# A change to a kernel

A Trainium2 kernel in Tile. Each change is traced through the code before it is run; then its result is given, and at the end why.

## The inputs

From the reference program:

~~~python
kernel_name = 'mk_flamingo_gated_d2_seqx_r4_80f387'
~~~

The reference program's inputs, by name, type and shape:

~~~text
x: float32 [8, 112, 512]
ctx_2048: float32 [8, 375, 512]
g_xattn: float32 [2]
g_ffn: float32 [2]
L0_xattn_decay: float32 []
L0_xattn_W_in: float32 [512, 512]
L0_xattn_b_in: float32 [512]
L0_xattn_W_out: float32 [512, 512]
L0_xattn_b_out: float32 [512]
L0_xattn_gamma: float32 [512]
L0_xattn_beta: float32 [512]
L0_ffn_router_w: float32 [32, 512]
L0_ffn_gate_w: float32 [32, 192, 512]
L0_ffn_up_w: float32 [32, 192, 512]
L0_ffn_down_w: float32 [32, 512, 192]
L1_xattn_W_fc: float32 [512, 512]
L1_xattn_b_fc: float32 [512]
L1_xattn_W_q: float32 [512, 512]
L1_xattn_b_q: float32 [512]
L1_xattn_W_k: float32 [512, 512]
L1_xattn_b_k: float32 [512]
L1_xattn_W_v: float32 [512, 512, 1, 1]
L1_xattn_b_v: float32 [512]
L1_ffn_w_router: float32 [2, 512]
L1_ffn_w_fc: float32 [2, 2048, 512]
L1_ffn_w_proj: float32 [2, 512, 2048]
~~~

## The kernel

This version passes the check below. Parts that the changes do not touch are left out, as marked.

~~~python
from contextlib import ExitStack
import concourse.bass as bass
import concourse.tile as tile
from concourse import mybir
from concourse.masks import make_identity
from concourse._compat import with_exitstack
F32 = mybir.dt.float32
F32R = mybir.dt.float32r
BF16 = mybir.dt.bfloat16
I32 = mybir.dt.int32
U32 = mybir.dt.uint32
AF = mybir.ActivationFunctionType
ALU = mybir.AluOpType
AX = mybir.AxisListType
P = 128
B = 8
T = 112
NTOK = B * T
D = 512
C = 4
S = 375
SP = 376
KC = 125
E0 = 32
I0 = 192
TOPK = 4
NX = 8
NH = 16
DH = 32
HID = 2048
NHC = HID // P
CAP1 = 512
PACE = 1.4
LEAD = 16
EPS = 1e-5
WROW = 2560
AUX = D + 2
TABW = 256
NXALL = 27
OOB = 1 << 20
@with_exitstack
def kernel_body(
    ctx: ExitStack,
    tc: tile.TileContext,
    x: bass.AP,
    ctxT: bass.AP,
    scal: bass.AP,
    rows: bass.AP,
# ... lines 49 to 52 left out
    w_moe: bass.AP,
    w_fc: bass.AP,
    w_q: bass.AP,
    w_k: bass.AP,
    w_v: bass.AP,
    rt2: bass.AP,
    f_fc: bass.AP,
    f_pr: bass.AP,
    out: bass.AP,
):
    nc = tc.nc
    PSUM = bass.MemoryType.PSUM
    G = nc.gpsimd
    pinned = [False]
    class Engine:
        def __init__(self, e):
            self.e = e
        def __getattr__(self, name):
            f = getattr(self.e, name)
            def call(*a, **k):
                r = f(*a, **k)
                return tc.keep_in_program_order(r) if pinned[0] else r
            return call
    V, A, PE = Engine(nc.vector), Engine(nc.scalar), Engine(nc.tensor)
    const = ctx.enter_context(tc.tile_pool(name="const", bufs=1))
    arena_p = ctx.enter_context(tc.tile_pool(name="arena", bufs=1))
    sm = ctx.enter_context(tc.tile_pool(name="sm", bufs=3))
    ps_p = ctx.enter_context(tc.tile_pool(name="ps", bufs=1, space=PSUM))
    dram = ctx.enter_context(tc.tile_pool(name="dram", bufs=1, space=bass.MemoryType.DRAM))
    F_W, R_W = 17560, 32864
    arena_f = arena_p.tile([P, F_W], F32, name="arena_f")
    arena_r = arena_p.tile([P, R_W], F32R, name="arena_r")
    def reg(off, shape, dt=F32, parts=P):
        n = 1
        for d in shape:
            n *= d
        assert off + n <= (R_W if dt == F32R else F_W), (off, shape)
        v = (arena_r if dt == F32R else arena_f)[:parts, off : off + n]
        if dt == I32:
            v = v.bitcast(dt)
        if len(shape) == 2:
            v = v.rearrange("p (a b) -> p a b", b=shape[1])
        elif len(shape) == 3:
            v = v.rearrange("p (a b c) -> p a b c", b=shape[1], c=shape[2])
        return v
    class Ring:
        def __init__(self, off, n=1, words=0):
            self.at = list(off) if isinstance(off, (list, tuple)) else [off + i * words for i in range(n)]
            self.i = 0
        def next(self, shape, dt=F32, parts=P):
            o = self.at[self.i % len(self.at)]
            self.i += 1
            return reg(o, shape, dt, parts)
    banks = ps_p.tile([P, 8, 512], F32, name="banks")
    class Banks:
        def __init__(self, *at):
            self.at = at
            self.i = 0
        def next(self):
            k = self.at[self.i % len(self.at)]
            self.i += 1
            return banks[:, k, :] if isinstance(k, int) else banks[:, k[0] : k[1] + 1, :]
    def lo_of(lo, src, hi, eng=None):
        (eng or V).tensor_tensor(lo, src, hi.bitcast(F32), ALU.subtract)
    def mm3(o, ah, al, bh, bl, start, stop):
        PE.matmul(o, ah, bh, start=start, stop=False)
        PE.matmul(o, ah, bl, start=False, stop=False)
        PE.matmul(o, al, bh, start=False, stop=stop)
    def rsqrt(o, var, n, name):
        v = sm.tile([T, n], F32, tag="rs_v", name=f"rsv_{name}")
        V.tensor_scalar(v, var, EPS, None, ALU.add)
        yi = sm.tile([T, n], I32, tag="rs_i", name=f"rsi_{name}")
# ... lines 125 to 127 left out
        t = sm.tile([T, n], F32, tag="rs_t", name=f"rst_{name}")
        for it in range(3):
            V.tensor_tensor(t, y, y, ALU.mult)
            V.tensor_tensor(t, t, v, ALU.mult)
            dst = o if it == 2 else y
            V.scalar_tensor_tensor(dst, t, 1.5, y, ALU.add, ALU.mult)
    ident = const.tile([P, P], F32, name="ident")
    make_identity(nc, ident)
    ones_bf = const.tile([T, T], BF16, name="ones_bf")
    G.memset(ones_bf, 1.0)
    tri = const.tile([T, T], BF16, name="tri")
    G.memset(tri, 1.0)
    G.affine_select(tri, tri, pattern=[[1, T]], compare_op=ALU.is_gt, fill=0.0, base=0, channel_multiplier=-1)
    iota_e = const.tile([T, E0], F32, name="iota_e")
    G.iota(iota_e, pattern=[[1, E0]], base=0, channel_multiplier=0, allow_small_or_imprecise_dtypes=True)
    tok_id = const.tile([T, B], I32, name="tok_id")
    G.iota(tok_id, pattern=[[T, B]], base=0, channel_multiplier=1)
    tw = const.tile([T, B, TOPK, 2], F32, name="tw")
    G.tensor_copy(tw[:, :, 0, 0], tok_id)
    for k in range(1, TOPK):
        G.tensor_scalar(tw[:, :, k, 0], tw[:, :, 0, 0], -float(OOB), None, ALU.add)
    scal_t = const.tile([P, 5], F32, name="scal_t")
    nc.sync.dma_start(scal_t, scal.broadcast_to([P, 5]))
    cols_t = const.tile([P, 4, C], F32, name="cols_t")
    nc.sync.dma_start(cols_t, cols)
    wx = [reg(i * 2048, [C, D], F32R) for i in range(6)]
    stage = Ring(11160)
    def load_split(src, h, l, eng):
        r = stage.next([C, D])
        nc.sync.dma_start(r, src)
        for i in range(2):
            h_, l_, r_ = h[:, 2 * i : 2 * i + 2, :], l[:, 2 * i : 2 * i + 2, :], r[:, 2 * i : 2 * i + 2, :]
            A.copy(h_, r_)
            lo_of(l_, r_, h_, eng[i])
    k_d = dram.tile([B, C, 2, P, SP], F32R, name="k_d")
    v_d = dram.tile([B, KC, 3, D], F32, name="v_d")
    cf_r, sf_r, vo_r = Ring(8768), Ring(10272), Ring(10648)
    ch_r, cl_r = Ring(12288), Ring(13792)
    sh_r, sl_r = Ring([15296, 19808]), Ring([16800, 21312])
    kk_r = Ring(18304, 2, 752)
    MM, EV = "products", "the rest"
    ctx_banks = Banks(0, 1, 2, 3)
    class Stream:
        def __init__(self, ring):
            self.ring = ring
            self.late = None
        def product(self, piece, then):
            ps = self.ring.next()
            for c in range(C):
                yield MM
                piece(ps, c)
                if c == 1:
                    yield from self.flush()
            self.late = lambda: then(ps)
        def flush(self):
            if self.late:
                yield EV
                self.late()
                self.late = None
    def ctx_batch(b):
        st = Stream(ctx_banks)
        cf = cf_r.next([C, SP])
        nc.sync.dma_start(cf, ctxT[b])
        if b == 0:
            load_split(w_fc, wx[0], wx[1], (V, V))
        yield EV
        ch, cl = ch_r.next([C, SP], F32R), cl_r.next([C, SP], F32R)
        A.copy(ch, cf)
        lo_of(cl, cf, ch, V if b == 0 else G)
        sh, sl = sh_r.next([C, SP], F32R), sl_r.next([C, SP], F32R)
        def sup(o):
            def piece(ps, c):
                mm3(ps[:, :SP], wx[0][:, c, o * P : (o + 1) * P], wx[1][:, c, o * P : (o + 1) * P],
                    ch[:, c, :], cl[:, c, :], c == 0, c == C - 1)
            def then(ps):
                sf = sf_r.next([SP])
                A.activation(sf, ps[:, :SP], AF.Relu, bias=cols_t[:, 0, o : o + 1])
                V.tensor_copy(sh[:, o, :], sf)
                lo_of(sl[:, o, :], sf, sh[:, o, :], G)
            return st.product(piece, then)
        def key(o):
            def piece(ps, c):
                mm3(ps[:, :SP], wx[2][:, c, o * P : (o + 1) * P], wx[3][:, c, o * P : (o + 1) * P],
                    sh[:, c, :], sl[:, c, :], c == 0, c == C - 1)
            def then(ps):
                kk = kk_r.next([2, SP], F32R)
                bk = cols_t[:, 2, o : o + 1]
                A.activation(kk[:, 0, :], ps[:, :SP], AF.Identity, bias=bk)
                V.scalar_tensor_tensor(kk[:, 1, :], ps[:, :SP], bk, kk[:, 0, :].bitcast(F32), ALU.add, ALU.subtract)
                nc.sync.dma_start(k_d[b, o].rearrange("s p t -> p s t").bitcast(F32), kk.bitcast(F32))
            return st.product(piece, then)
        def value(j):
            def piece(ps, c):
                mm3(ps[:KC, :], sh[:, c, j * KC : (j + 1) * KC], sl[:, c, j * KC : (j + 1) * KC],
                    wx[4][:, c, :], wx[5][:, c, :], c == 0, c == C - 1)
            def then(ps):
                vo = vo_r.next([D], parts=KC)
                A.copy(vo, ps[:KC, :])
                nc.sync.dma_start(v_d[b, :, j, :], vo)
            return st.product(piece, then)
        for o in range(C):
            yield from sup(o)
        if b == 0:
            load_split(w_k, wx[2], wx[3], (G, V))
            load_split(w_v, wx[4], wx[5], (G, G))
        for o in range(C):
            yield from key(o)
        for j in range(3):
            yield from value(j)
        yield from st.flush()
    def run(*gens):
        for g_ in gens:
            for _ in g_:
                pass
    NPRE, NFIRST = 6, 3
    run(ctx_batch(0))
    tg = const.tile([P, 5], F32, name="tg")
    A.activation(tg[:, 0:4], scal_t[:, 0:4], AF.Tanh)
    A.activation(tg[:, 4:5], scal_t[:, 4:5], AF.Sigmoid)
    one = const.tile([P, 1], F32, name="one")
    V.memset(one, 1.0)
    scan = reg(17048, [S])
    V.tensor_tensor_scan(scan, tg[:, 4:5].broadcast_to([P, S]), one.broadcast_to([P, S]), 0.0, ALU.mult, ALU.add)
    V.tensor_scalar(scan, scan, 1.0 / S, None, ALU.mult)
    csum = const.tile([P, 1], F32, name="csum")
    V.tensor_reduce(csum, scan, AX.X, ALU.add)
    mT = const.tile([P, C, B], F32, name="mT")
    cm_r = Ring(0, 2, 1504)
    chain = Banks(4, 5, 6, 7)
    junk = banks[:, 7, :S]
    for b in range(B):
        cm = cm_r.next([C, SP])
        nc.sync.dma_start(cm, ctxT[b])
        for c in range(C):
            V.tensor_tensor_reduce(junk, cm[:, c, :S], scan, 1.0, 0.0, ALU.mult, ALU.add, mT[:, c, b : b + 1])
    w_in_t = reg(3008, [C, D])
    nc.sync.dma_start(w_in_t, w_in)
    w_out_t = reg(5056, [C, D])
    nc.sync.dma_start(w_out_t, w_out)
    x_t = []
    for b in range(B):
        t = reg(13464 + b * D, [D], parts=T)
        if b < B - 1:
            nc.sync.dma_start(t, x[b * T : (b + 1) * T])
        x_t.append(t)
    summ = reg(8256, [D], parts=B)
    nc.sync.dma_start(summ, rows[:, 3].broadcast_to([B, D]))
    gb_t = reg(7104, [2, D], parts=T)
    nc.sync.dma_start(gb_t, rows[:, 0:2].broadcast_to([T, 2, D]))
    wrt_t = reg(8128, [C, E0])
    nc.sync.dma_start(wrt_t, w_rt)
    bv_t = const.tile([T, D], F32, name="bv_t")
    nc.sync.dma_start(bv_t, rows[:, 2].broadcast_to([T, D]))
    ztab = reg(13208, [2, 64, 2])
    G.memset(ztab, 0.0)
    G.memset(ztab[:, 0, :, 0], float(OOB))
    tab_d = [dram.tile([P, TABW, 2], F32, name=f"tab_d{k}") for k in range(TOPK)]
    for k in range(TOPK):
        nc.sync.dma_start(
            tab_d[k].rearrange("p (r n) t -> p r (n t)", n=64),
            ztab[:, min(k, 1)].rearrange("p n t -> p (n t)").unsqueeze(1).broadcast_to([P, TABW // 64, 128]),
        )
    nc.sync.dma_start(x_t[B - 1], x[(B - 1) * T :])
    bsum = const.tile([P, C], F32, name="bsum")
    V.tensor_scalar(bsum, cols_t[:, 3, :], csum, None, ALU.mult)
    uT = const.tile([P, C, B], F32, name="uT")
    pu = chain.next()
    for o in range(C):
        for c in range(C):
            PE.matmul(pu[:, o * B : (o + 1) * B], w_in_t[:, c, o * P : (o + 1) * P], mT[:, c, :], start=c == 0, stop=c == C - 1)
    V.tensor_tensor(
        uT, pu[:, 0 : C * B].rearrange("p (o b) -> p o b", b=B), bsum.unsqueeze(2).broadcast_to([P, C, B]), ALU.add
    )
    pz = chain.next()
    for c in range(C):
        PE.matmul(pz[:B, :], uT[:, c, :], w_out_t[:, c, :], start=c == 0, stop=c == C - 1)
    V.tensor_tensor(summ, summ, pz[:B, :], ALU.add)
    G.tensor_scalar(gb_t, gb_t, tg[:T, 0:1], None, ALU.mult)
    G.tensor_scalar(bv_t, bv_t, tg[:T, 1:2], None, ALU.mult)
    xn_d = dram.tile([NTOK, D], F32, name="xn_d")
    x2_d = dram.tile([NTOK, D], F32, name="x2_d")
    y_r = Ring(0, 4, 512)
    xn_r = Ring(2048, 4, 512)
    xnT_r = Ring(4096, 2, 448)
    oh_r = Ring(4992, 2, 256)
    cum0 = const.tile([T, B + 1, E0], BF16, name="cum0")
    V.memset(cum0[:, 0, :], 0.0)
    def stats(src, mv, name):
        st = sm.tile([T, 6], F32, tag="st", name=f"st{name}")
        V.bn_stats(st, src)
        V.bn_aggr(mv, st)
    def scales(mv, n, name):
        rs = sm.tile([T, n], F32, tag="rs", name=f"rs{name}")
        rsqrt(rs, mv[:, :, 1], n, name)
        nm = sm.tile([T, n], F32, tag="nm", name=f"nm{name}")
        V.scalar_tensor_tensor(nm, mv[:, :, 0], -1.0, rs, ALU.mult, ALU.mult)
        return rs, nm
    def route(b0, n, pl):
        bs = slice(b0, b0 + n)
        o_ = 5504 + b0 // 2 % 2 * 80
        mx8, ix8 = reg(o_, [n, 8], parts=T), reg(o_ + 16, [n, 8], I32, parts=T).bitcast(U32)
        idf, wts, pos = [reg(o_ + 32 + 8 * i, [n, TOPK], parts=T) for i in range(3)]
        blk, adr = [reg(o_ + 56 + 8 * i, [n, TOPK], I32, parts=T) for i in range(2)]
        for i in range(n):
            V.max(mx8[:, i, :], pl[:, i, :])
            V.max_index(ix8[:, i, :], mx8[:, i, :], pl[:, i, :])
        V.tensor_copy(idf, ix8[:, :, 0:TOPK])
        oh = oh_r.next([n * TOPK, E0], parts=T)
        V.tensor_tensor(
            oh,
# ... lines 338 to 341 left out
        mask = sm.tile([T, n, E0], BF16, tag="mask", name=f"mask_{b0}")
# ... lines 343 to 348 left out
        PE.matmul(pp, ones_bf, cum0[:, bs, :].rearrange("p t e -> p (t e)"), start=False, stop=True)
        V.tensor_tensor(wts, mx8[:, :, 0:TOPK], mx8[:, :, 0:1].broadcast_to([T, n, TOPK]), ALU.subtract)
        A.activation(wts, wts, AF.Exp)
        oh4 = oh.rearrange("p (t k) e -> p t k e", k=TOPK)
# ... lines 353 to 360 left out
        ws = sm.tile([T, n], F32, tag="ws", name=f"ws_{b0}")
# ... lines 362 to 373 left out
    for g in range(2):
        mv = const.tile([T, 4, 2], F32, name=f"mva_{g}")
        for i in range(4):
            stats(x_t[4 * g + i], mv[:, i, :], f"a_{g}_{i}")
        rs = const.tile([T, 4], F32, name=f"rsa_{g}")
        rsqrt(rs, mv[:, :, 1], 4, f"a{g}")
        nm = const.tile([T, 4], F32, name=f"nma_{g}")
        V.scalar_tensor_tensor(nm, mv[:, :, 0], -1.0, rs, ALU.mult, ALU.mult)
        x_sc.append((rs, nm))
    for g in range(2):
        rs, nm = x_sc[g]
        mv2 = sm.tile([T, 4, 2], F32, tag="mv", name=f"mvb_{g}")
        pys = []
        for i in range(4):
            b = 4 * g + i
            y = y_r.next([D], parts=T)
            A.activation(y, x_t[b], AF.Identity, bias=nm[:, i : i + 1], scale=rs[:, i : i + 1])
            py = chain.next()[:T, :]
            PE.matmul(py, ident[:B, b : b + 1].broadcast_to([B, T]), summ, start=True, stop=False)
            PE.matmul(py, ident[:T, :T], y, start=False, stop=True)
            stats(py, mv2[:, i, :], f"b_{b}")
            G.tensor_tensor(x_t[b], x_t[b], gb_t[:, 1, :], ALU.add)
            pys.append(py)
        rs2, nm2 = scales(mv2, 4, f"b{g}")
        mv3 = sm.tile([T, 4, 2], F32, tag="mv", name=f"mvc_{g}")
        xns = []
        for i in range(4):
            b = 4 * g + i
            xn = xn_r.next([D], parts=T)
            A.activation(xn, pys[i], AF.Identity, bias=nm2[:, i : i + 1], scale=rs2[:, i : i + 1])
            (G if i % 2 == 0 else V).tensor_tensor(xn, xn, gb_t[:, 0, :], ALU.mult)
            V.tensor_tensor(x_t[b], x_t[b], xn, ALU.add)
            stats(x_t[b], mv3[:, i, :], f"c_{b}")
            xns.append(xn)
        rs3, nm3 = scales(mv3, 4, f"c{g}")
        for r in range(2):
            pl = None
            for i in range(2 * r, 2 * r + 2):
                b = 4 * g + i
                xn = xns[i]
                A.activation(xn, x_t[b], AF.Identity, bias=nm3[:, i : i + 1], scale=rs3[:, i : i + 1])
                nc.sync.dma_start(xn_d[b * T : (b + 1) * T], xn)
                nc.sync.dma_start(x2_d[b * T : (b + 1) * T], x_t[b])
                pt = chain.next()
                for c in range(C):
                    PE.transpose(pt[:, c * T : (c + 1) * T], xn[:, c * P : (c + 1) * P], ident[:T, :T])
                xnT = xnT_r.next([C * T])
                A.copy(xnT, pt[:, : C * T])
                if pl is None:
                    pl = chain.next()[:T, 0 : 2 * E0].rearrange("p (t e) -> p t e", e=E0)
                for c in range(C):
                    PE.matmul(pl[:, i % 2, :], xnT[:, c * T : (c + 1) * T], wrt_t[:, c, :], start=c == 0, stop=c == C - 1)
            route(4 * g + 2 * r, 2, pl)
    tabr = reg(13464, [TOPK, 2 * E0])
    for k in range(TOPK):
        nc.sync.dma_start(tabr[:, k, :], tab_d[k][:, 0:E0].rearrange("p n t -> p (n t)"))
    tab = const.tile([P, TABW, 2], F32, name="tab")
    sidx = const.tile([P, E0], I32, name="sidx")
    gidx = const.tile([P, E0], I32, name="gidx")
    def indices(t, si, gi):
        V.tensor_copy(si, t[:, :, 0])
        V.tensor_scalar(gi, t[:, :, 0], float(NTOK - 1), None, ALU.min)
    V.tensor_reduce(tab[:, 0:E0, :].rearrange("p n t -> p (n t)"), tabr.rearrange("p k n -> p n k"), AX.X, ALU.add)
    indices(tab[:, 0:E0, :], sidx, gidx)
    for b in range(1, NFIRST):
        run(ctx_batch(b))
    pcnt = chain.next()[:1, 0:E0]
    PE.matmul(pcnt, ones_bf[:, 0:1], cum0[:, B, :], start=True, stop=True)
    xbi = const.tile([1, E0], I32, name="xbi")
    V.tensor_scalar(xbi, pcnt, 1.0, -1.0, ALU.max, ALU.add)
    V.tensor_scalar(xbi, xbi, 7, None, ALU.arith_shift_right)
    xb = const.tile([1, E0], F32, name="xb")
    V.tensor_copy(xb, xbi)
    inc = const.tile([1, E0], F32, name="inc")
    V.tensor_tensor_scan(inc, one[0:1].broadcast_to([1, E0]), xb, 0.0, ALU.mult, ALU.add)
    le = reg(4096, [NXALL, E0], parts=1)
    V.tensor_tensor(
        le,
        inc.unsqueeze(1).broadcast_to([1, NXALL, E0]),
        iota_e[0:1, 0:NXALL].unsqueeze(2).broadcast_to([1, NXALL, E0]),
        ALU.is_le,
    )
    ex_f = const.tile([1, NXALL + 1], F32, name="ex_f")
    V.tensor_reduce(ex_f[:, 0:NXALL], le, AX.X, ALU.add)
    V.tensor_scalar(ex_f[:, NXALL : NXALL + 1], inc[:, E0 - 1 : E0], float(NX), -float(NX), ALU.max, ALU.add)
    cx_f = const.tile([1, NXALL], F32, name="cx_f")
    V.tensor_tensor(le, le, xb.unsqueeze(1).broadcast_to([1, NXALL, E0]), ALU.mult)
    V.tensor_reduce(cx_f, le, AX.X, ALU.add)
    V.tensor_tensor(cx_f, iota_e[0:1, 0:NXALL], cx_f, ALU.subtract)
    none = const.tile([1, NXALL], F32, name="none")
    V.tensor_scalar(none, ex_f[:, 0:NXALL], float(E0), 7.0, ALU.is_ge, ALU.mult)
# ... lines 465 to 468 left out
    eid = const.tile([1, NXALL + 1], I32, name="eid")
    V.tensor_copy(eid, ex_f)
    cid = const.tile([1, NXALL], I32, name="cid")
    V.tensor_copy(cid, cx_f)
    tabx = reg(13720, [TOPK, 2 * (TABW - E0)])
    for k in range(TOPK):
        nc.sync.dma_start(tabx[:, k, :], tab_d[k][:, E0:TABW].rearrange("p n t -> p (n t)"))
    V.tensor_reduce(tab[:, E0:TABW, :].rearrange("p n t -> p (n t)"), tabx.rearrange("p k n -> p n k"), AX.X, ALU.add)
    tx = const.tile([P, NX, 2], F32, name="tx")
    for i in range(NX):
        col = nc.vector.value_load(cid[0:1, i : i + 1], min_val=E0, max_val=TABW - 1)
        V.tensor_copy(tx[:, i : i + 1, :], tab[:, bass.ds(col, 1), :])
    sidx_x = const.tile([P, NX], I32, name="sidx_x")
    gidx_x = const.tile([P, NX], I32, name="gidx_x")
    indices(tx, sidx_x, gidx_x)
    raw_r = Ring([11160, 0, 1280, 2560, 3840, 12440, 13720, 15000, 16280])
    xg_r, sg_r, h_r, yo_r = Ring(5824, 2, 512), Ring(6848, 2, 192), Ring(7232, 2, 256), Ring(7744, 2, 512)
    ws_r = Ring(19808, 2, 5120)
    xh_r, xl_r = Ring(30048, 2, 512), Ring(31072, 2, 512)
    hh_r, hl_r = Ring(32096, 2, 256), Ring(32608, 2, 128)
    turn_banks, prod_banks = Banks(4, 5), Banks((0, 1), (2, 3))
    ctx_banks.at = (6, 7)
    sh_r.at, sl_r.at = [15296], [16800]
    def moe_block(blk, iv=None):
        ra, rb = raw_r.next([1280]), raw_r.next([1280])
        if iv is not None:
            rv = nc.sync.value_load(eid[0:1, bass.ds(iv + NX, 1)], min_val=0, max_val=E0 - 1)
            src = w_moe[bass.ds(rv, 1)].rearrange("o p w -> (o p) w")
            col = nc.vector.value_load(cid[0:1, bass.ds(iv + NX, 1)], min_val=E0, max_val=TABW - 1)
            tcol = const.tile([P, 1, 2], F32, name="tcol")
            V.tensor_copy(tcol, tab[:, bass.ds(col, 1), :])
            scol = const.tile([P, 1], I32, name="scol")
            gcol = const.tile([P, 1], I32, name="gcol")
            indices(tcol, scol, gcol)
            wcol = tcol[:, 0, 1:2]
        elif blk < E0:
            src = w_moe[blk]
            gcol, scol, wcol = gidx[:, blk : blk + 1], sidx[:, blk : blk + 1], tab[:, blk, 1:2]
        else:
            i = blk - E0
            rv = nc.sync.value_load(eid[0:1, i : i + 1], min_val=0, max_val=E0 - 1)
            src = w_moe[bass.ds(rv, 1)].rearrange("o p w -> (o p) w")
            gcol, scol, wcol = gidx_x[:, i : i + 1], sidx_x[:, i : i + 1], tx[:, i, 1:2]
        nc.sync.dma_start(ra, src[:, 0:1280])
        nc.sync.dma_start(rb, src[:, 1280:2560])
        ws = ws_r.next([5120], F32R)
        wh, wl = ws[:, 0:2560], ws[:, 2560:5120]
        A.copy(wh[:, 0:1280], ra)
        lo_of(wl[:, 0:1280], ra, wh[:, 0:1280])
        A.copy(wh[:, 1280:2560], rb)
        lo_of(wl[:, 1280:2048], rb[:, 0:768], wh[:, 1280:2048])
        lo_of(wl[:64, 2048:2560], rb[:64, 768:1280], wh[:64, 2048:2560], G)
        xg = xg_r.next([D])
        G.indirect_dma_start(
# ... lines 523 to 528 left out
        A.copy(xh, pt)
        lo_of(xl, pt, xh)
        pg = prod_banks.next()
        for c in range(C):
# ... lines 533 to 543 left out
        A.copy(hh, ph[:, : 2 * P])
        lo_of(hl, ph[:, 0:P], hh[:, 0:P])
        V.tensor_tensor(hh[64:128, P : 2 * P], ph[64:128, P : 2 * P], hh[64:128, P : 2 * P].bitcast(F32), ALU.subtract)
        py = pg[:, 1, :]
        mm3(py, hh[:, 0:P], hl, wh[:, 1536:2048], wl[:, 1536:2048], True, False)
# ... lines 549 to 551 left out
        A.activation(yo, py, AF.Copy, scale=wcol)
# ... lines 553 to 556 left out
    for blk in range(E0 + NX):
        moe_block(blk)
    for b in range(NFIRST, NPRE):
        run(ctx_batch(b))
    n_more = nc.values_load(eid[0:1, NXALL : NXALL + 1], min_val=0, max_val=NXALL - NX)
    with tc.For_i(0, n_more) as iv:
        moe_block("x", iv)
    NT4 = 4 * T
    n2_r = Ring(12580)
    xTh, xTl = reg(12288, [C, NT4], F32R), reg(14080, [C, NT4], F32R)
    rh, rl = reg(15872, [C, NT4], F32R), reg(17664, [C, NT4], F32R)
    for b in range(B):
        nc.sync.dma_start(x_t[b], x2_d[b * T : (b + 1) * T])
    def layernorm(xn, xt, name):
        st = sm.tile([T, 6], F32, tag="st", name=f"st{name}")
        V.bn_stats(st, xt)
        mv = sm.tile([T, 2], F32, tag="mv1", name=f"mv{name}")
        V.bn_aggr(mv, st)
        rs = sm.tile([T, 1], F32, tag="rs1", name=f"rs{name}")
        rsqrt(rs, mv[:, 1:2], 1, name)
        V.tensor_scalar(xn, xt, mv[:, 0:1], rs, ALU.subtract, ALU.mult)
    q_d = dram.tile([B, 2, P, C * T], F32R, name="q_d")
    wq = [reg(27904, [C, D], F32R), reg(29952, [C, D], F32R)]
    refT = reg(10788, [C, NT4])
    ref_banks = Banks(4, 5, 6, 7)
    SC = DH ** -0.5
    bq_t = const.tile([P, C], F32, name="bq_t")
    def ref_q(g):
        st = Stream(ref_banks)
        if g == 0:
            stage = reg(3072, [C, D])
            nc.sync.dma_start(stage, w_q)
            A.activation(stage, stage, AF.Copy, scale=-SC)
            V.tensor_scalar(bq_t, cols_t[:, 1, :], -SC, None, ALU.mult)
            A.copy(wq[0], stage)
            lo_of(wq[1], stage, wq[0])
        for i in range(4):
            yield EV
            b = 4 * g + i
            xn = n2_r.next([D], parts=T)
            layernorm(xn, x_t[b], f"n2_{b}")
            yield MM
            pt = ref_banks.next()
            for c in range(C):
                PE.transpose(pt[:, c * T : (c + 1) * T], xn[:, c * P : (c + 1) * P], ident[:T, :T])
            yield EV
            ptv = pt[:, : C * T].rearrange("p (c t) -> p c t", t=T)
            hi = xTh[:, :, i * T : (i + 1) * T]
            A.copy(hi, ptv)
            lo_of(xTl[:, :, i * T : (i + 1) * T], ptv, hi)
            G.tensor_tensor(x_t[b], x_t[b], bv_t, ALU.add)
        qq = reg(12288, [8, C * T], F32R)
        def ref(o):
            def piece(ps, c):
                mm3(ps[:, :NT4], wx[0][:, c, o * P : (o + 1) * P], wx[1][:, c, o * P : (o + 1) * P],
                    xTh[:, c, :], xTl[:, c, :], c == 0, c == C - 1)
            def then(ps):
                A.activation(refT[:, o, :], ps[:, :NT4], AF.Relu, bias=cols_t[:, 0, o : o + 1])
                V.tensor_copy(rh[:, o, :], refT[:, o, :])
                lo_of(rl[:, o, :], refT[:, o, :], rh[:, o, :])
            return st.product(piece, then)
        def query(o):
            def piece(ps, c):
                mm3(ps[:, :NT4], wq[0][:, c, o * P : (o + 1) * P], wq[1][:, c, o * P : (o + 1) * P],
                    rh[:, c, :], rl[:, c, :], c == 0, c == C - 1)
            def then(ps):
                bq = bq_t[:, o : o + 1]
                psv = ps[:, :NT4].rearrange("p (i t) -> p i t", t=T)
                qh, ql = qq[:, 0:4, o * T : (o + 1) * T], qq[:, 4:8, o * T : (o + 1) * T]
                A.activation(qh, psv, AF.Identity, bias=bq)
                V.scalar_tensor_tensor(ql, psv, bq, qh.bitcast(F32), ALU.add, ALU.subtract)
            return st.product(piece, then)
        for o in range(C):
            yield from ref(o)
        for o in range(C):
            yield from query(o)
        yield from st.flush()
        for i in range(4):
            nc.sync.dma_start(q_d[4 * g + i].rearrange("s p t -> p s t").bitcast(F32), qq[:, i : i + 5 : 4, :].bitcast(F32))
        for i in range(4):
            b = 4 * g + i
            yield MM
            prf = ref_banks.next()
            for c in range(C):
                PE.transpose(prf[:T, c * P : (c + 1) * P], refT[:, c, i * T : (i + 1) * T], ident)
            yield EV
            V.scalar_tensor_tensor(x_t[b], prf[:T, :], tg[:T, 1:2], x_t[b], ALU.mult, ALU.add)
    vb_r = Ring(0, 2, 1536)
    ks_r, qs_r = Ring(19808, 3, 1504), Ring(24320, 2, 1792)
    pe_r, pT_r = Ring(3072, 4, 376), Ring(4576, 6, 336)
    aT_r, t1_r = Ring(6592, 1, 448), Ring(7040)
    n3_r, ax_r = Ring(7552, 2, 512), Ring(8576, 2, AUX)
    rt2_t = reg(9604, [2, D], parts=T)
    NHB = B * NH
    s_banks, a_banks = Banks(0, 1, 2), Banks(3, 4, 5)
    cur = {}
    def load_b(b):
        qs = qs_r.next([4 * C * T], F32R, parts=96)
        G.dma_start(qs[0:32], q_d[b, 0].rearrange("(r j) t -> r (j t)", j=4))
        G.dma_start(qs[32:96], q_d[b].rearrange("s (r j) t -> (s r) (j t)", j=4))
        vb = vb_r.next([3, D], parts=KC)
        nc.sync.dma_start(vb, v_d[b])
        cur["b", b] = (qs.rearrange("p (j c t) -> p j c t", c=C, t=T), vb, sm.tile([T, C, 4], F32, tag="ssum", name=f"ssum_{b}"))
    def load_k(g):
        ks = ks_r.next([4 * SP], F32R, parts=96)
        kb = k_d[g // C, g % C]
        G.dma_start(ks[0:64], kb.rearrange("s (r j) t -> (s r) (j t)", j=4))
        G.dma_start(ks[64:96], kb[0].rearrange("(r j) t -> r (j t)", j=4))
        cur["k", g] = ks.rearrange("p (j t) -> p j t", t=SP)
    def score(h):
        b, c, j = h // NH, h // 4 % C, h % 4
        ps = s_banks.next()
        PE.matmul(ps[:T, :SP], cur["b", b][0][:, j, c, :], cur["k", h // 4][:, j, :], start=True, stop=True)
        cur["s", h] = ps
    def row_max(h):
        nmx = sm.tile([T, 1], F32, tag="nmx", name=f"nmx_{h}")
        V.tensor_reduce(nmx, cur["s", h][:T, :S], AX.X, ALU.min)
        cur["m", h] = nmx
    def prob(h):
        b, c, j = h // NH, h // 4 % C, h % 4
        pe = pe_r.next([S], parts=T)
        A.activation(pe, cur["s", h][:T, :S], AF.Exp, bias=cur["m", h], scale=-1.0, accum_out=cur["b", b][2][:, c, j : j + 1])
        cur["e", h] = pe
    def turn(h):
        pt = a_banks.next()
        for n in range(3):
            PE.transpose(pt[:KC, n * T : (n + 1) * T], cur["e", h][:, n * KC : (n + 1) * KC], ident[:T, :T])
        cur["u", h] = pt
    def fetch(h):
        pT = pT_r.next([3 * T], parts=KC)
        (V.tensor_copy if h % 8 in (1, 4, 6) else A.copy)(pT, cur["u", h][:KC, : 3 * T])
        cur["t", h] = pT
    def values(g):
# ... lines 690 to 702 left out
    def keep(g):
        b, c = g // C, g % C
        if c == 0:
            cur["a", b] = aT_r.next([C * T])
        A.copy(cur["a", b][:, c * T : (c + 1) * T], cur["o", g][:, 0:T])
    cum = const.tile([T, B + 1, 2], BF16, name="cum")
    V.memset(cum[:, 0, :], 0.0)
    def close(b):
# ... lines 711 to 714 left out
        V.reciprocal(ssum, ssum)
        yield
        t1 = t1_r.next([NH, DH], parts=T)
        V.tensor_tensor(
            t1,
# ... lines 720 to 724 left out
        V.scalar_tensor_tensor(x_t[b], t1, tg[:T, 1:2], x_t[b], ALU.mult, ALU.add)
        yield
        xn = n3_r.next([D], parts=T)
        layernorm(xn, x_t[b], f"n3_{b}")
        ax = ax_r.next([AUX], parts=T)
        G.tensor_copy(ax[:, :D], x_t[b])
        G.tensor_copy(ax[:, D + 1 : D + 2].bitcast(I32), tok_id[:, b : b + 1])
        yield from [None] * 4
        l2 = sm.tile([T, 2], F32, tag="l2", name=f"l2_{b}")
        for e in range(2):
            V.tensor_tensor_reduce(t1, xn, rt2_t[:, e, :], 1.0, 0.0, ALU.mult, ALU.add, l2[:, e : e + 1])
        mx = sm.tile([T, 1], F32, tag="mx2", name=f"mx2_{b}")
        V.tensor_tensor(mx, l2[:, 0:1], l2[:, 1:2], ALU.max)
        ex = sm.tile([T, 2], F32, tag="ex2", name=f"ex2_{b}")
        V.tensor_scalar(ex, l2, mx, None, ALU.subtract)
        m2 = sm.tile([T, 2], BF16, tag="m2", name=f"m2_{b}")
        V.tensor_tensor(m2[:, 1:2], l2[:, 1:2], l2[:, 0:1], ALU.is_gt)
        V.tensor_tensor(m2[:, 0:1], l2[:, 1:2], l2[:, 0:1], ALU.is_le)
        V.tensor_tensor(cum[:, b + 1, :], cum[:, b, :], m2, ALU.add)
        yield from [None] * 3
        es = sm.tile([T, 1], F32, tag="es2", name=f"es2_{b}")
        A.activation(ex, ex, AF.Exp, accum_out=es)
        pc = a_banks.next()
        PE.matmul(pc[:T, 0:2], tri, m2, start=True, stop=False)
        PE.matmul(pc[:T, 0:2], ones_bf, cum[:, b, :], start=False, stop=True)
        yield
        V.reciprocal(es, es)
        V.tensor_scalar(ax[:, D : D + 1], es, tg[:T, 3:4], None, ALU.mult)
        s2 = sm.tile([T, 2], F32, tag="s2", name=f"s2_{b}")
        V.tensor_tensor(s2, pc[:T, 0:2], m2, ALU.mult)
        s3 = sm.tile([T, 1], F32, tag="s3", name=f"s3_{b}")
        V.tensor_tensor(s3, s2[:, 0:1], s2[:, 1:2], ALU.add)
        s4 = sm.tile([T, 1], F32, tag="s4", name=f"s4_{b}")
        V.scalar_tensor_tensor(s4, s3, float(CAP1), m2[:, 1:2], ALU.is_ge, ALU.max)
        su = sm.tile([T, 1], I32, tag="su", name=f"su_{b}")
        V.scalar_tensor_tensor(su, s4, float(CAP1), s3, ALU.mult, ALU.add)
        G.indirect_dma_start(x3_d[:, :], bass.IndirectOffsetOnAxis(ap=su.bitcast(U32), axis=0), xn, None)
        G.indirect_dma_start(ax_d[:, :], bass.IndirectOffsetOnAxis(ap=su.bitcast(U32), axis=0), ax, None)
    class Filler:
        def __init__(self, *gens):
            self.gens = list(gens)
            self.kind = None
            self.done = 0
            self.step()
        def step(self):
            while self.gens:
                self.kind = next(self.gens[0], None)
                if self.kind is not None:
                    return
                self.gens.pop(0)
                self.done += 1
            self.kind = None
        def go(self, kind):
            if self.kind == kind:
                self.step()
        def until(self, n):
            while self.done < n and self.kind is not None:
                self.step()
    NS1 = 2 * CAP1
    NS1X = NS1 + NTOK - CAP1
    x3_d = dram.tile([NS1X, D], F32, name="x3_d")
    ax_d = dram.tile([NS1X, AUX], F32, name="ax_d")
    zaux = reg(1536, [AUX])
    G.memset(zaux, 0.0)
    G.memset(zaux[:, D + 1 : D + 2].bitcast(I32), OOB)
    run(ref_q(0))
    nc.sync.dma_start(
        x3_d.rearrange("(p r) d -> p r d", p=P),
# ... lines 793 to 798 left out
    nc.sync.dma_start(rt2_t, rt2.broadcast_to([T, 2, D]))
    ctx_banks.at = ref_banks.at = (6, 7)
    cf_r, sf_r, vo_r = Ring(10788), Ring(12292), Ring(12668)
    pinned[0] = True
    fill = Filler(ref_q(1), *[ctx_batch(b) for b in range(NPRE, B)])
    closing = []
    load_b(0)
# ... lines 806 to 813 left out
    for h in range(NHB + 4):
# ... lines 815 to 823 left out
        if 0 < h <= NHB:
            fetch(h - 1)
        fill.go(EV)
        if h % 4 == 1 and h > 4:
            values(h // 4 - 1)
# ... lines 829 to 836 left out
        if h % NH == 3 and h > 4:
            closing.append(close(h // NH - 1))
        for g_ in closing[:]:
            if next(g_, MM) == MM:
                closing.remove(g_)
        pace += PACE
        while pace >= 1:
            fill.go(MM)
            pace -= 1
    pinned[0] = False
    run(*closing)
    NTB = CAP1 // P
    x3_banks, hid_banks = Banks(6, 7), Banks(4, 5)
    fg_r, fr_r = Ring([4096, 22528, 8192, 0]), Ring(0, 3, 1024)
    gx = [[reg(12288 + (2 * e + i) * 2048, [C, CAP1], F32R) for i in range(2)] for e in range(2)]
    a1_r, a2_r, o_r = Ring(3072, 2, 512), Ring(4096, 2, 512), Ring(7168, 2, 512)
    ah_r, al_r = Ring(20480, 2, 512), Ring(21504, 2, 512)
    x3_r, axg_r = Ring(5120, 4, 512), Ring(8704, 4, AUX)
    def xT_load(row, gh, gl, name):
        xg = x3_r.next([D])
        nc.sync.dma_start(xg, x3_d[row])
        pt = x3_banks.next()
        for c in range(C):
            PE.transpose(pt[:, c * P : (c + 1) * P], xg[:, c * P : (c + 1) * P], ident)
        ptv = pt.rearrange("p (c t) -> p c t", t=P)
        A.copy(gh, ptv)
        lo_of(gl, ptv, gh)
    def ffn(e, gh, gl, py, name):
        n = len(py) * P
        for hg in range(NHC // 2):
            fg = fg_r.next([4, 1024], F32R)
            fw = fr_r.next([1024])
            sf_, sp_ = (f_fc[e, hg], f_pr[e, hg]) if isinstance(e, int) else (
                f_fc[bass.ds(e, 1), hg].rearrange("o p a b c -> (o p) a b c"), f_pr[bass.ds(e, 1), hg].rearrange("o p a b -> (o p) a b"))
            nc.sync.dma_start(fw, sf_.rearrange("p a b c -> p (a b c)"))
            A.copy(fg[:, 0, :], fw)
            lo_of(fg[:, 1, :], fw, fg[:, 0, :])
            pw = fr_r.next([1024])
            nc.sync.dma_start(pw, sp_.rearrange("p a b -> p (a b)"))
            A.copy(fg[:, 2, :], pw)
            lo_of(fg[:, 3, :], pw, fg[:, 2, :])
            for i in range(2):
                hc = hg * 2 + i
# ... lines 880 to 889 left out
                V.tensor_copy(ah, a2)
                lo_of(al, a2, ah)
                for tb, py_ in enumerate(py):
                    s_ = slice(tb * P, (tb + 1) * P)
                    mm3(py_, ah[:, s_], al[:, s_],
                        fg[:, 2, i * D : (i + 1) * D], fg[:, 3, i * D : (i + 1) * D], hc == 0, hc == NHC - 1)
    def emit(row, py_):
        axg = axg_r.next([AUX])
        nc.sync.dma_start(axg, ax_d[row])
        o_t = o_r.next([D])
        V.scalar_tensor_tensor(o_t, py_, axg[:, D : D + 1], axg[:, :D], ALU.mult, ALU.add)
        G.indirect_dma_start(
            out[:, :], bass.IndirectOffsetOnAxis(ap=axg[:, D + 1 : D + 2].bitcast(U32), axis=0), o_t, None,
            bounds_check=NTOK - 1, oob_is_err=False,
        )
# ... lines 905 to 909 left out
        py = [banks[:, tb, :] for tb in range(NTB)]
# ... lines 911 to 915 left out
    nb = const.tile([1, 2], I32, name="nb")
    nf = const.tile([1, 2], F32, name="nf")
# ... lines 918 to 931 left out
def _pack(inputs):
    import numpy as np
    g = {k: np.asarray(v) for k, v in inputs.items()}
    def wT(w):
        w = w.reshape(D, D)
        return np.ascontiguousarray(w.T.reshape(C, P, D).transpose(1, 0, 2))
    def by_dim(w):
        return w.reshape(C, 4, DH, -1).swapaxes(1, 2).reshape(w.shape)
    a = {}
    a["x"] = np.ascontiguousarray(g["x"].reshape(NTOK, D))
    cx = g["ctx_2048"][:, ::-1, :].transpose(0, 2, 1).reshape(B, C, P, S).transpose(0, 2, 1, 3)
    cT = np.zeros((B, P, C, SP), cx.dtype)
    cT[..., :S] = cx
    a["ctxT"] = cT
    sc = np.empty((1, 5), np.float32)
    sc[0, 0:2] = g["g_xattn"]
# ... lines 948 to 976 left out
def kernel(**inputs):
# ... lines 978 to 984 left out
    for name, a in _pack(inputs).items():
        arrays[f"in_{name}_dram"] = a
        args.append(nc.dram_tensor(f"in_{name}_dram", a.shape, _mybir.dt.from_np(a.dtype), kind="ExternalInput").ap())
    args.append(nc.dram_tensor("out_0_dram", (NTOK, D), _mybir.dt.float32, kind="ExternalOutput").ap())
# ... lines 989 to 993 left out
~~~

## The check

Each version is built for the chip and then run in the instruction-level simulator with its race detector on. The run must end, and the outputs must be finite and agree with the reference within bounds. A version can fail by a data race, a semaphore race, a deadlock, NaN or inf, wrong values, a read of memory that it has not written, or a refusal by the build. The simulator fills memory that was never written with NaN and refuses most reads of bytes that still belong to an earlier tile. Tile gives a tile its slot at its first write; tiles of one tag take their slots in the order in which the code first writes them, while other ready work may be reordered; a deadlock over slots is found when the kernel is built.

## Change 1, to the kernel above

~~~diff
--- before.py
+++ after.py
@@ -152,9 +152,11 @@
     nc.sync.dma_start(cols_t, cols)
     wx = [reg(i * 2048, [C, D], F32R) for i in range(6)]
     stage = Ring(11160)
-    def load_split(src, h, l, eng):
+    def load(src):
         r = stage.next([C, D])
         nc.sync.dma_start(r, src)
+        return r
+    def split(r, h, l, eng):
         for i in range(2):
             h_, l_, r_ = h[:, 2 * i : 2 * i + 2, :], l[:, 2 * i : 2 * i + 2, :], r[:, 2 * i : 2 * i + 2, :]
             A.copy(h_, r_)
@@ -162,7 +164,7 @@
     k_d = dram.tile([B, C, 2, P, SP], F32R, name="k_d")
     v_d = dram.tile([B, KC, 3, D], F32, name="v_d")
     cf_r, sf_r, vo_r = Ring(8768), Ring(10272), Ring(10648)
-    ch_r, cl_r = Ring(12288), Ring(13792)
+    ch_r, cl_r = Ring([12288, 22816]), Ring([13792, 24320])
     sh_r, sl_r = Ring([15296, 19808]), Ring([16800, 21312])
     kk_r = Ring(18304, 2, 752)
     MM, EV = "products", "the rest"
@@ -184,16 +186,20 @@
                 yield EV
                 self.late()
                 self.late = None
-    def ctx_batch(b):
-        st = Stream(ctx_banks)
-        cf = cf_r.next([C, SP])
-        nc.sync.dma_start(cf, ctxT[b])
-        if b == 0:
-            load_split(w_fc, wx[0], wx[1], (V, V))
-        yield EV
+    def ctx_split(cf, lo_eng):
         ch, cl = ch_r.next([C, SP], F32R), cl_r.next([C, SP], F32R)
         A.copy(ch, cf)
-        lo_of(cl, cf, ch, V if b == 0 else G)
+        lo_of(cl, cf, ch, lo_eng)
+        return ch, cl
+    def ctx_batch(b, parts=None):
+        st = Stream(ctx_banks)
+        early = parts is not None
+        if not early:
+            cf = cf_r.next([C, SP])
+            nc.sync.dma_start(cf, ctxT[b])
+            yield EV
+            parts = ctx_split(cf, G)
+        ch, cl = parts
         sh, sl = sh_r.next([C, SP], F32R), sl_r.next([C, SP], F32R)
         def sup(o):
             def piece(ps, c):
@@ -202,7 +208,10 @@
             def then(ps):
                 sf = sf_r.next([SP])
                 A.activation(sf, ps[:, :SP], AF.Relu, bias=cols_t[:, 0, o : o + 1])
-                V.tensor_copy(sh[:, o, :], sf)
+                if early:
+                    A.activation(sh[:, o, :], ps[:, :SP], AF.Relu, bias=cols_t[:, 0, o : o + 1])
+                else:
+                    V.tensor_copy(sh[:, o, :], sf)
                 lo_of(sl[:, o, :], sf, sh[:, o, :], G)
             return st.product(piece, then)
         def key(o):
@@ -213,7 +222,12 @@
                 kk = kk_r.next([2, SP], F32R)
                 bk = cols_t[:, 2, o : o + 1]
                 A.activation(kk[:, 0, :], ps[:, :SP], AF.Identity, bias=bk)
-                V.scalar_tensor_tensor(kk[:, 1, :], ps[:, :SP], bk, kk[:, 0, :].bitcast(F32), ALU.add, ALU.subtract)
+                if early:
+                    kf = sf_r.next([SP])
+                    A.activation(kf, ps[:, :SP], AF.Identity, bias=bk)
+                    lo_of(kk[:, 1, :], kf, kk[:, 0, :], G)
+                else:
+                    V.scalar_tensor_tensor(kk[:, 1, :], ps[:, :SP], bk, kk[:, 0, :].bitcast(F32), ALU.add, ALU.subtract)
                 nc.sync.dma_start(k_d[b, o].rearrange("s p t -> p s t").bitcast(F32), kk.bitcast(F32))
             return st.product(piece, then)
         def value(j):
@@ -227,9 +241,8 @@
             return st.product(piece, then)
         for o in range(C):
             yield from sup(o)
-        if b == 0:
-            load_split(w_k, wx[2], wx[3], (G, V))
-            load_split(w_v, wx[4], wx[5], (G, G))
+        if early:
+            yield None
         for o in range(C):
             yield from key(o)
         for j in range(3):
@@ -240,7 +253,6 @@
             for _ in g_:
                 pass
     NPRE, NFIRST = 6, 3
-    run(ctx_batch(0))
     tg = const.tile([P, 5], F32, name="tg")
     A.activation(tg[:, 0:4], scal_t[:, 0:4], AF.Tanh)
     A.activation(tg[:, 4:5], scal_t[:, 4:5], AF.Sigmoid)
@@ -252,17 +264,29 @@
     csum = const.tile([P, 1], F32, name="csum")
     V.tensor_reduce(csum, scan, AX.X, ALU.add)
     mT = const.tile([P, C, B], F32, name="mT")
-    cm_r = Ring(0, 2, 1504)
+    cm_r = Ring(0, 3, 1504)
     chain = Banks(4, 5, 6, 7)
     junk = banks[:, 7, :S]
+    first = []
+    r_fc = load(w_fc)
     for b in range(B):
         cm = cm_r.next([C, SP])
         nc.sync.dma_start(cm, ctxT[b])
+        if b == 0:
+            split(r_fc, wx[0], wx[1], (V, V))
+        if b < NFIRST:
+            first.append(ctx_batch(b, ctx_split(cm, V)))
         for c in range(C):
             V.tensor_tensor_reduce(junk, cm[:, c, :S], scan, 1.0, 0.0, ALU.mult, ALU.add, mT[:, c, b : b + 1])
-    w_in_t = reg(3008, [C, D])
+        if b == 1:
+            split(load(w_k), wx[2], wx[3], (G, V))
+            while next(first[0]):
+                pass
+        if b == 4:
+            split(load(w_v), wx[4], wx[5], (G, G))
+    w_in_t = reg(4512, [C, D])
     nc.sync.dma_start(w_in_t, w_in)
-    w_out_t = reg(5056, [C, D])
+    w_out_t = reg(6560, [C, D])
     nc.sync.dma_start(w_out_t, w_out)
     x_t = []
     for b in range(B):
@@ -270,11 +294,11 @@
         if b < B - 1:
             nc.sync.dma_start(t, x[b * T : (b + 1) * T])
         x_t.append(t)
-    summ = reg(8256, [D], parts=B)
+    summ = reg(9760, [D], parts=B)
     nc.sync.dma_start(summ, rows[:, 3].broadcast_to([B, D]))
-    gb_t = reg(7104, [2, D], parts=T)
+    gb_t = reg(8608, [2, D], parts=T)
     nc.sync.dma_start(gb_t, rows[:, 0:2].broadcast_to([T, 2, D]))
-    wrt_t = reg(8128, [C, E0])
+    wrt_t = reg(9632, [C, E0])
     nc.sync.dma_start(wrt_t, w_rt)
     bv_t = const.tile([T, D], F32, name="bv_t")
     nc.sync.dma_start(bv_t, rows[:, 2].broadcast_to([T, D]))
@@ -401,7 +425,7 @@
             b = 4 * g + i
             xn = xn_r.next([D], parts=T)
             A.activation(xn, pys[i], AF.Identity, bias=nm2[:, i : i + 1], scale=rs2[:, i : i + 1])
-            (G if i % 2 == 0 else V).tensor_tensor(xn, xn, gb_t[:, 0, :], ALU.mult)
+            V.tensor_tensor(xn, xn, gb_t[:, 0, :], ALU.mult)
             V.tensor_tensor(x_t[b], x_t[b], xn, ALU.add)
             stats(x_t[b], mv3[:, i, :], f"c_{b}")
             xns.append(xn)
@@ -435,8 +459,7 @@
         V.tensor_scalar(gi, t[:, :, 0], float(NTOK - 1), None, ALU.min)
     V.tensor_reduce(tab[:, 0:E0, :].rearrange("p n t -> p (n t)"), tabr.rearrange("p k n -> p n k"), AX.X, ALU.add)
     indices(tab[:, 0:E0, :], sidx, gidx)
-    for b in range(1, NFIRST):
-        run(ctx_batch(b))
+    run(*first)
     pcnt = chain.next()[:1, 0:E0]
     PE.matmul(pcnt, ones_bf[:, 0:1], cum0[:, B, :], start=True, stop=True)
     xbi = const.tile([1, E0], I32, name="xbi")
@@ -488,7 +511,7 @@
     hh_r, hl_r = Ring(32096, 2, 256), Ring(32608, 2, 128)
     turn_banks, prod_banks = Banks(4, 5), Banks((0, 1), (2, 3))
     ctx_banks.at = (6, 7)
-    sh_r.at, sl_r.at = [15296], [16800]
+    ch_r.at, cl_r.at, sh_r.at, sl_r.at = [12288], [13792], [15296], [16800]
     def moe_block(blk, iv=None):
         ra, rb = raw_r.next([1280]), raw_r.next([1280])
         if iv is not None:
~~~

### Trace

1. The diff, hunk by hunk.
- `load_split` becomes `load` (stage slot, F 11160..13208) and `split` (A.copy plus `lo_of`).
- `ch_r`, `cl_r` gain second slots at R 22816 and 24320.
- `ctx_split` is factored out; `ctx_batch` takes optional `parts`, and `early` marks those batches.
- Early `sup`: `sh` comes from a second ACT Relu of the PSUM bank. Early `key`: `kf` in the `sf_r` slot, with the low half made on G.
- Early batches yield `None` between `sup` and `key`; the weight loads leave the generator.
- `run(ctx_batch(0))` goes. The mean loop now loads and splits for b = 0..2 and runs batch 0's `sup`; `cm_r` has 3 slots.
- `w_in_t`, `w_out_t`, `summ`, `gb_t`, `wrt_t` move by 1504 words.
- The `gb_t` multiply is always on V. `run(*first)` replaces batches 1 and 2. `ch_r.at`, `cl_r.at` are narrowed before the experts.

2. Generator control. `first.append(ctx_batch(b, ctx_split(cm, V)))` evaluates `ctx_split` at once, but the body of `ctx_batch` waits for its first `next`. At b=1, `while next(first[0])` receives "products" and "the rest", both truthy, through four `sup` products, then `yield None` ends the loop before any StopIteration. `run(*first)` resumes after that yield with `key(0)`. For batches 1 and 2 the `None` goes by inside `for _ in g_`. Would `Filler.step` mistake a `None` for an end? Its batches 6 and 7 come from `ctx_batch(b)` with `parts=None`, so `early` is False and no `None` is yielded.

3. `ch`/`cl` slots. b=0: 12288 and 13792. b=1: 22816 and 24320. b=2: 12288 and 13792 again. Is batch 0 done with them by then? Its readers are the `mm3` calls of `sup(0..3)`, all issued in the b=1 trip, before trip 2 calls `ctx_split`. The one part left pending is `st.late` of `sup(3)`, which reads `ps`, `sf`, `sh`, not `ch`. So the overwrite follows its readers in program order, and Tile adds the wait. Extents: 22816+1504=24320, 24320+1504=25824, below 32864. `sl` slot 1 ends at 21312+1504=22816, so it only touches.

4. `sh`/`sl` slots are taken at the first `next`. Batch 0 takes 15296 at trip 1, batch 1 takes 19808 in `run`, batch 2 takes 15296. Batch 0's `key` and `value` complete in program order within `run` before `first[2]` starts, so nothing live is replaced. `kk_r` keeps its 18304..19808.

5. Pending evacuation. `sup(0..3)` take banks 0..3; bank 3 stays unread until `key(0)` reaches c=1, after all routing. Does anything write bank 3 meanwhile? `chain = Banks(4, 5, 6, 7)` and `junk` is bank 7; nothing printed in between draws from `ctx_banks`. `key(0)` takes bank 0, whose `then` was flushed during `sup(1)`. The late `then` writes `sf` at 10272..10648, checked next.

6. F arena during the mean and routing part. `cm_r` 0..4512. `w_in_t` 4512..6560. `w_out_t` 6560..8608. `gb_t` 8608+1024=9632. `wrt_t` 9632+128=9760. `summ` 9760+512=10272. `sf` 10272..10648, `vo` 10648..11160, stage to 13208, `ztab` 13208+256=13464, `x_t` 13464..17560. These are contiguous without overlap, except `scan` at 17048 under `x_t[7]`, whose load comes after the loop that reads `scan`.
The routing rings (`y_r` 0..2048, `xn_r` to 4096, `xnT_r` to 4992, `oh_r` to 5504, `route` regions to 5664) overlap only `cm`, `w_in_t`, which are read before by `pu` and the mean loop. Part of `route` is left out and is not guessed at.

7. Does `cf_r` at 8768..10272 now hit `gb_t`, `wrt_t`, `summ`? It does by address, but the only uses of `cf_r` are batches from 3 on, issued after the expert blocks; the last reads of `gb_t` and `wrt_t` are in the routing loop, earlier in program order. The expert rings `xg_r` 5824 to `yo_r` end 8768 likewise start after routing. Dependencies order each overwrite.

8. First reads. `r_fc = load(w_fc)` precedes `split` at b=0, so `wx[0]` and `wx[1]` are written before the `sup` of trip 1. `wx[2]`, `wx[3]` are split at b=1, `wx[4]`, `wx[5]` at b=4, each ahead of `key` and `value` in `run`. The stage slot is reused for `w_k` only after `w_fc`'s split, and for `w_v` after `w_k`'s. `tg`, `one`, `scan` are still written before the loop. `cm` slot 0 is reloaded at b=3 after batch 0's split and its four reductions.

9. Legality of the new operands. `lo_of(kk[:, 1, :], kf, kk[:, 0, :], G)` reads `kf` and `kk` from SBUF; the Trainium skill's PSUM page bars GpSimd from PSUM, and neither operand is there. The ACT Relu into F32R `sh` reads PSUM and writes SBUF, which ScalarE may do; `kk[:, 0, :]` already has that form. `ctx_split(cm, V)` subtracts two SBUF operands starting at partition 0.

10. Values. For `sup`, `sf` is the F32 Relu and `sh` the same function rounded to F32R, so `sf - sh` is still the remainder. For `key`, `kf` is `ps + bk` in F32 and the remainder is against `kk[:, 0, :]`: the old formula. `kf` shares the single `sf_r` slot with successive uses; each G read comes before the next ACT write in program order and gets a wait. The context data is the same `ctxT[b]`, with the zero column 375 included. The V multiply of `xn` by gate is arithmetically the same.

11. Later regions. `ws_r` 19808..30048 covers the second slots of `ch`, `cl`, `sh`, `sl`; batch 1 uses them before `moe_block` in program order. With `ch_r.at` set to one entry, `self.i % 1` gives 0, so batches 3..7 stay at 12288 and 13792, clear of `ws_r`. No pool tag, tile name or semaphore is added, so no slot cycle arises from the printed lines. Each reader of a PSUM bank is ordered with its writer by Tile, and early `sup`/`key` read a bank from ACT alone.

12. Weighing. No fault stands. The riskiest new access is batch 2's write of `ch` slot 0 while batch 0 is suspended; `while next(first[0])` at b=1 closes it by issuing all of batch 0's `sup` matmuls beforehand. The moved F regions abut exactly. The forecast is that the version passes, with the residual doubt in unprinted lines.

Verdict before the run: it passes the check (chance of passing: 90 in 100).

### Result

The version passed the check.

## Why change 1 passed

A near version produced NaN or inf:

~~~text
NonfiniteError: v_d_96 has 192000 nan elements, 100%
~~~

From that version to this one:

~~~diff
--- before.py
+++ after.py
@@ -242,5 +242,6 @@
         for o in range(C):
             yield from sup(o)
-        yield None
+        if early:
+            yield None
         for o in range(C):
             yield from key(o)
~~~

The easiest place to break was the pause between `sup` and `key`. Batch 0 needs it, because `while next(first[0])` stops on a falsy value; batches 1 and 2 yield it too, but `run` walks past it. `Filler.step` reads the same value as the end of a generator: `self.kind = next(self.gens[0], None)`, and for `None` it runs `self.gens.pop(0)` and `self.done += 1`. This rule comes from the code.

Batches 6 and 7 go through it: `Filler(ref_q(1), *[ctx_batch(b) for b in range(NPRE, B)])` with `NPRE` 6 and `B` 8. `if early:` keeps the pause from them, because they are built without `parts`.

The near version had a bare `yield None`. Batches 6 and 7 were then dropped after their `sup` products and counted as done, so `until` could not notice. Their `key` and `value` products never ran, and `nc.sync.dma_start(v_d[b, :, j, :], vo)` was never issued for them. The later `nc.sync.dma_start(vb, v_d[b])` reads 125·3·512 = 192000 elements, the message's count, all NaN. The message names `v_d` but no batch; batch 6 is likely. `k_d` for those batches was equally unwritten. Batches 0 to 5 were safe, since `for _ in g_` walks past a `None`, and batch 0, whose `None` ends the `while`, is resumed by `run(*first)`.

On a chip. No chip run of this version is shown, and a pass in the simulator leaves that open.

The trace in hindsight. The forecast was right. Step 2 decided it: it asked whether `Filler.step` takes a `None` for an end and closed it with `early` being False for batches 6 and 7; the `if early:` that makes this count is exactly what the near version lacked. Step 12 names another access as the riskiest, the second use of `ch` slot 0; no run shows that one failing. The recounts hold: F regions meet at 4512, 6560, 8608, 9632, 9760 and 10272, and `ch`/`cl` second slots end at 25824. Step 6 set aside part of `route`, which is left out. The pass settles, for the simulator only, the suspended batch 0, its pending bank 3 and the moved regions.

To carry over. When a generator gains a pause value, check every loop that drives it, here `while next(...)`, `for _ in g_` and `Filler.step`, for one that takes the value as exhaustion and drops the remaining work.
